# A change to a kernel

A Trainium2 kernel in Tile for eight cores. Each change is traced through the code before it is run; then its result is given, and at the end why.

## The inputs

From the reference program:

~~~python
kernel_name = 'mk_prb_d1_jaxref_r8_792660'
~~~

The reference program's inputs, by name, type and shape, before any split over the cores:

~~~text
L0_attn_resid: bfloat16 [4, 1024, 256]
L0_attn_norm_w: bfloat16 [256]
L0_attn_skip_w: bfloat16 [512, 256]
L0_attn_in_w: bfloat16 [512, 256]
L0_attn_conv_w: bfloat16 [512, 4]
L0_attn_conv_b: bfloat16 [512]
L0_attn_wd1: bfloat16 [128, 512]
L0_attn_wd2: bfloat16 [512, 128]
L0_attn_wd2_b: bfloat16 [512]
L0_attn_wB: bfloat16 [16, 512]
L0_attn_wC: bfloat16 [16, 512]
L0_attn_A_log: bfloat16 [512, 16]
L0_attn_W_D: bfloat16 [512]
L0_attn_out_w: bfloat16 [256, 512]
L0_ffn_Wr: bfloat16 [256, 8]
L0_ffn_W1: bfloat16 [8, 256, 512]
L0_ffn_V1: bfloat16 [8, 256, 512]
L0_ffn_W2: bfloat16 [8, 512, 256]
~~~

## The kernel

This version passes the check below.

~~~python
import concourse.bass as bass
import concourse.tile as tile
from concourse import mybir
from concourse.libnrt import PhysicalAddress, get_dma_mask_from_physical, logical_to_physical_core_id
F32 = mybir.dt.float32
BF16 = mybir.dt.bfloat16
U32 = mybir.dt.uint32
I32 = mybir.dt.int32
ACT = mybir.ActivationFunctionType
ALU = mybir.AluOpType
AX = mybir.AxisListType
ET = mybir.EngineType
L = 1024
D = 256
E = 512
EH = 256
N = 16
NE = 8
FF = 512
EPS = 1e-5
CHUNKS = [(0, 256), (256, 512), (768, 256)]
NCH = len(CHUNKS)
NG = 4
NB = 15
def input_shard_spec():
    return {
        "L0_attn_resid": (("core_a", "core_b"), None, None),
        "L0_attn_skip_w": ("hbm", None),
        "L0_attn_wd2": ("hbm", None),
        "L0_attn_wd2_b": ("hbm",),
        "L0_attn_A_log": ("hbm", None),
        "L0_attn_W_D": ("hbm",),
    }
def kernel(tc, ins, outs):
    from contextlib import ExitStack
    with ExitStack() as st:
        _body(tc, ins, outs, st)
def _body(tc, ins, outs, st):
    nc = tc.nc
    out = outs[0]
    x_in = ins["L0_attn_resid"]
    pid = nc.partition_id()
    j = pid % 2
    def pool(name, bufs=1):
        return st.enter_context(tc.sbuf_pool(name=name, bufs=bufs))
    def psum(name, bufs):
        return st.enter_context(tc.psum_pool(name=name, bufs=bufs))
    cp = pool("const")
    sm = pool("small", 1)
    dap = pool("dap", 8)
    hp = pool("hp", 4)
    hpp = pool("hpp", 4)
    mp = pool("moe", 3)
    slp = pool("slp", 5)
    wep = pool("wep", 4)
    cbp = pool("cbp", 5)
    dgp = pool("dgp", 5)
    dr = st.enter_context(tc.tile_pool(name="dram", bufs=1, space=bass.MemoryType.DRAM))
    ps_mm = psum("psmm", 4)
    ps_b = psum("psb", 2)
    ps_y = psum("psy", 1)
    yrecv = [cp.tile([128, 2, n // 2], BF16, name=f"yrecv{c}") for c, (t0, n) in enumerate(CHUNKS)]
    gath = [dr.tile([8, n // 2, D], BF16, name=f"gath{c}") for c, (t0, n) in enumerate(CHUNKS)]
    ident = cp.tile([128, 128], BF16, name="ident")
    zero = cp.tile([128, 512], BF16, name="zero")
    nc.vector.memset(zero[:], 0.0)
    nc.gpsimd.memset(ident[:], 1.0)
    nc.gpsimd.affine_select(out=ident[:], in_=ident[:], compare_op=ALU.is_equal, fill=0.0,
                            base=0, pattern=[[-1, 128]], channel_multiplier=1)
    for c, (t0, n) in enumerate(CHUNKS):
        nc.gpsimd.dma_start(out=gath[c][:].rearrange("r (i p) d -> p r i d", p=128).rearrange("p r i d -> p (r i) d"),
                            in_=zero[:, 0:D].unsqueeze(1).to_broadcast([128, n // 32, D]))
    cc = st.enter_context(tc.collective(
        replica_groups=[list(range(8))],
        shared_outs=[t[:] for t in yrecv] + [t[:] for t in gath],
        sems=2 * NCH))
    st.enter_context(tc.manual_schedule(engines={ET.PE, ET.Activation, ET.DVE}))
    def ctile(shape, dt, name):
        return cp.tile(shape, dt, name=name)
    dma = nc.sync.dma_start
    adma = nc.scalar.dma_start
    xa = ctile([128, 8, D], BF16, "xa")
    xv = x_in[0].rearrange("(i p) d -> p i d", p=128)
    inw = ctile([128, 4, D], BF16, "inw")
    nw = ctile([128, 2], BF16, "nw")
    cw = ctile([128, 4, 4], BF16, "cw")
    alog = ctile([128, 2, N], BF16, "alog")
    cb = ctile([128, 4], BF16, "cb")
    wd1 = ctile([128, E], BF16, "wd1")
    wbc = ctile([32, E], BF16, "wbc")
    wd2 = ctile([128, 2, 128], BF16, "wd2")
    wd2b = ctile([128, 2], BF16, "wd2b")
    skw = ctile([128, 2, D], BF16, "skw")
    wD = ctile([128, 2], BF16, "wD")
    xo = ctile([128, 4, D], BF16, "xo")
    wr = ctile([128, 2, NE], BF16, "wr")
    outw = ctile([128, 2, E], BF16, "outw")
    dma(out=xa[:, 0:2, :], in_=xv[:, 0:2, :])
    adma(out=inw[:], in_=ins["L0_attn_in_w"].rearrange("(i p) d -> p i d", p=128))
    dma(out=nw[:], in_=ins["L0_attn_norm_w"].rearrange("(k p) -> p k", p=128))
    adma(out=cw[:], in_=ins["L0_attn_conv_w"].rearrange("(i p) k -> p i k", p=128))
    dma(out=xa[:, 2:8, :], in_=xv[:, 2:8, :])
    adma(out=alog[:], in_=ins["L0_attn_A_log"].rearrange("(i p) n -> p i n", p=128))
    dma(out=wd1[:], in_=ins["L0_attn_wd1"][:, :])
    dma(out=wbc[0:16, :], in_=ins["L0_attn_wB"][:, :])
    dma(out=wbc[16:32, :], in_=ins["L0_attn_wC"][:, :])
    dma(out=wd2[:], in_=ins["L0_attn_wd2"].rearrange("(i p) r -> p i r", p=128))
    dma(out=cb[:], in_=ins["L0_attn_conv_b"].rearrange("(i p) -> p i", p=128))
    dma(out=wd2b[:], in_=ins["L0_attn_wd2_b"].rearrange("(i p) -> p i", p=128))
    for c, (t0, n) in enumerate(CHUNKS):
        k = n // 256
        i0 = t0 // 256
        dma(out=xo[:, i0:i0 + k, :],
            in_=x_in[0, bass.ds(j * (n // 2) + t0, n // 2), :].rearrange("(i p) d -> p i d", p=128))
    dma(out=skw[:], in_=ins["L0_attn_skip_w"].rearrange("(i p) d -> p i d", p=128))
    dma(out=wD[:], in_=ins["L0_attn_W_D"].rearrange("(i p) -> p i", p=128))
    dma(out=wr[:], in_=ins["L0_ffn_Wr"].rearrange("(k p) e -> p k e", p=128))
    dma(out=outw[:], in_=ins["L0_attn_out_w"].rearrange("(i p) e -> p i e", p=128))
    irep = ctile([128, 128, NG], BF16, "irep")
    nc.gpsimd.memset(irep[:], 1.0)
    nc.gpsimd.affine_select(out=irep[:], in_=irep[:], compare_op=ALU.is_equal, fill=0.0,
                            base=0, pattern=[[-1, 128], [0, NG]], channel_multiplier=1)
    ones = ctile([128, 128], BF16, "ones")
    nc.vector.memset(ones[:], 1.0)
    epsb = ctile([128, 1], F32, "epsb")
    nc.vector.memset(epsb[:], EPS)
    eps2b = ctile([128, 1], F32, "eps2b")
    nc.vector.memset(eps2b[:], EPS * EPS)
    iota8 = ctile([128, 4, 8], F32, "iota8")
    for e in range(8):
        nc.gpsimd.memset(iota8[:, :, e:e + 1], float(e))
    thr = ctile([128, NE, 4], F32, "thr")
    for k in range(4):
        nc.gpsimd.memset(thr[:, :, k:k + 1], 128.0 * k + 0.5)
    iob = ctile([1, NB, NE], F32, "iob")
    for k in range(NB):
        nc.gpsimd.memset(iob[:, k:k + 1, :], k + 0.5)
    tri = ctile([128, 128], BF16, "tri")
    nc.gpsimd.memset(tri[:], 1.0)
    nc.gpsimd.affine_select(out=tri[:], in_=tri[:], compare_op=ALU.is_gt, fill=0.0,
                            base=0, pattern=[[1, 128]], channel_multiplier=-1)
    xs_d = dr.tile([NB * 128, D], BF16, name="xs_d")
    y_d = dr.tile([NB * 128, D], BF16, name="y_d")
    fill = nc.gpsimd.dma_start(out=xs_d[:].rearrange("(b p) d -> p b d", p=128),
                        in_=zero[:, 0:D].unsqueeze(1).to_broadcast([128, NB, D]))
    xin = ctile([128, 4, 3 + L], BF16, "xin")
    nc.gpsimd.memset(xin[:, :, 0:3], 0.0)
    rot = {"k": 0, "seq": [(ps_mm, "mm")] * 4 + [(ps_y, "py1")]}
    def banks(*seq):
        rot["seq"] = list(seq)
    def bank():
        rot["k"] += 1
        return rot["seq"][rot["k"] % len(rot["seq"])]
    def mm512():
        p, tag = bank()
        return p.tile([128, 512], F32, name="mm", tag=tag)
    def mmb():
        p, tag = bank()
        return p.tile([128, 1024], BF16, name="mmb", tag=tag)
    pw = ps_y.tile([128, 512], F32, name="pw", tag="py0")
    def warm(k):
        for _ in range(k):
            nc.tensor.matmul(pw[:], lhsT=zero[:, 0:128], rhs=zero[:], start=True, stop=True)
    warm(9)
    negA = ctile([128, 2, N], F32, "negA")
    def prep_negA():
        nc.scalar.activation(negA[:], alog[:], ACT.Exp)
        nc.vector.tensor_scalar(negA[:], negA[:], -1.0, None, op0=ALU.mult)
    mva = ctile([128, 8, 2], F32, "mva")
    s12 = ctile([128, 8], F32, "s12")
    rnT = ctile([128, 2, L], BF16, "rnT")
    rn = xa
    def stats(mv, xt, i):
        stt = sm.tile([128, nc.vector.BN_STATS_DIM], F32, name=f"bnst{i % 2}")
        nc.vector.bn_stats(stt[:], xt[:, i, :])
        nc.vector.bn_aggr(mv[:, i, :], stt[:])
    def front_stats(b0, b1):
        for i in range(b0, b1):
            stats(mva, xa, i)
    def front_sd(b0, b1):
        nc.scalar.activation(s12[:, b0:b1], mva[:, b0:b1, 1], ACT.Sqrt, bias=eps2b[:], scale=1.0 + EPS)
        nc.vector.reciprocal(s12[:, b0:b1], s12[:, b0:b1])
    def front_rn(b0, b1):
        for i in range(b0, b1):
            nc.vector.tensor_scalar(rn[:, i, :], xa[:, i, :], mva[:, i, 0:1], s12[:, i:i + 1],
                                    op0=ALU.subtract, op1=ALU.mult)
    def front_ln_b(b0, b1):
        pt = mmb()
        w = (b1 - b0) * 128
        for kk in range(2):
            for i in range(b0, b1):
                o = kk * w + (i - b0) * 128
                nc.tensor.transpose(pt[:, o:o + 128], rn[:, i, kk * 128:(kk + 1) * 128], ident[:])
        src = pt[:, 0:2 * w].rearrange("p (k t) -> p k t", k=2)
        if b0 in (0, 2):
            nc.vector.tensor_copy(rnT[:, :, b0 * 128:b1 * 128], src)
        else:
            nc.scalar.copy(rnT[:, :, b0 * 128:b1 * 128], src)
    nwf = ctile([128, 2], F32, "nwf")
    nc.vector.tensor_copy(nwf[:], nw[:])
    cbf = ctile([128, 4], F32, "cbf")
    wd2bf = ctile([128, 2], F32, "wd2bf")
    inwT = ctile([128, 2, E], BF16, "inwT")
    skwT = ctile([128, 2, EH], BF16, "skwT")
    dcw = ctile([128, 4, 4, 128], BF16, "dcw")
    wd1T = ctile([128, 4, 128], BF16, "wd1T")
    wbcT = ctile([128, 4, 32], BF16, "wbcT")
    wd2T = ctile([128, EH], BF16, "wd2T")
    dwD = ctile([128, 2, 128], BF16, "dwD")
    def prep_inw():
        for kk in range(2):
            pt = mmb()
            for i in range(4):
                nc.tensor.transpose(pt[:, i * 128:(i + 1) * 128], inw[:, i, kk * 128:(kk + 1) * 128], ident[:])
            if kk == 0:
                nc.scalar.activation(inwT[:, kk, :], pt[:, 0:512], ACT.Copy, scale=nwf[:, kk:kk + 1])
            else:
                nc.vector.tensor_scalar(inwT[:, kk, :], pt[:, 0:512], nwf[:, kk:kk + 1], None, op0=ALU.mult)
    def prep_dcw():
        for i in range(4):
            nc.gpsimd.affine_select(out=dcw[:, i, :, :], in_=cw[:, i, :].unsqueeze(2).to_broadcast([128, 4, 128]),
                                    compare_op=ALU.is_equal, fill=0.0, base=0, pattern=[[0, 4], [-1, 128]], channel_multiplier=1)
    def prep_wd():
        nc.vector.tensor_copy(cbf[:], cb[:])
        pt = mmb()
        for i in range(4):
            nc.tensor.transpose(pt[:, i * 128:(i + 1) * 128], wd1[:, i * 128:(i + 1) * 128], ident[:])
            nc.tensor.transpose(pt[:, 512 + i * 32:512 + (i + 1) * 32], wbc[:, i * 128:(i + 1) * 128], ident[0:32, 0:32])
        nc.vector.tensor_copy(wd1T[:].rearrange("p i r -> p (i r)"), pt[:, 0:512])
        nc.vector.tensor_copy(wbcT[:].rearrange("p i r -> p (i r)"), pt[:, 512:640])
        pt = mmb()
        for i in range(2):
            nc.tensor.transpose(pt[:, i * 128:(i + 1) * 128], wd2[:, i, :], ident[:])
        nc.vector.tensor_copy(wd2T[:], pt[:, 0:256])
        nc.vector.tensor_copy(wd2bf[:], wd2b[:])
        nc.gpsimd.affine_select(out=dwD[:], in_=wD[:].unsqueeze(2).to_broadcast([128, 2, 128]),
                                compare_op=ALU.is_equal, fill=0.0, base=0, pattern=[[0, 2], [-1, 128]], channel_multiplier=1)
    def prep_skip():
        pt = mmb()
        for kk in range(2):
            for i in range(2):
                nc.tensor.transpose(pt[:, (2 * kk + i) * 128:(2 * kk + i + 1) * 128],
                                    skw[:, i, kk * 128:(kk + 1) * 128], ident[:])
        for kk in range(2):
            nc.vector.tensor_scalar(skwT[:, kk, :], pt[:, kk * 256:256 + kk * 256], nwf[:, kk:kk + 1], None, op0=ALU.mult)
    carry = ctile([128, N, 2], F32, "carry")
    cdram = dr.tile([N, L], BF16, name="cdram")
    ctt = ctile([16, 512], BF16, "ctt")
    class Front:
        pass
    ft = {}
    def ftile(c, shape, dt, name):
        key = (name, c % 2)
        if key not in ft:
            ft[key] = pool(f"ft_{name}{c % 2}")
        return ft[key].tile(shape, dt, name=f"{name}{c % 2}")
    def front_steps(c):
        t0, n = CHUNKS[c]
        nb = n // 128
        fr = Front()
        fr.c = c
        steps = []
        def alloc():
            fr.xc = ftile(c, [128, 4, n], BF16, "xc")
            fr.g = ftile(c, [128, 2, n], BF16, "g")
            fr.r = ftile(c, [128, n], BF16, "r")
            fr.dl = ftile(c, [128, 2, n], F32, "dl")
            fr.ct = ctt[:, 0:n]
            fr.cbc = []
            fr.dg = []
            fr.bn = ftile(c, [128, nb, N], BF16, "bn")
            fr.u = ftile(c, [128, 2, n], BF16, "u")
            fr.uT = ftile(c, [128, nb, EH], BF16, "uT")
        def inproj(i):
            if i == 0:
                alloc()
            p = mm512()
            for kk in range(2):
                nc.tensor.matmul(p[:, 0:n], lhsT=inwT[:, kk, i * 128:(i + 1) * 128], rhs=rnT[:, kk, t0:t0 + n],
                                 start=kk == 0, stop=kk == 1)
            if c == 0 and i % 2 == 0:
                nc.vector.tensor_copy(xin[:, i, 3 + t0:3 + t0 + n], p[:, 0:n])
            else:
                nc.scalar.copy(xin[:, i, 3 + t0:3 + t0 + n], p[:, 0:n])
        def conv(i):
            p = mm512()
            for k in range(4):
                nc.tensor.matmul(p[:, 0:n], lhsT=dcw[:, i, k, :], rhs=xin[:, i, t0 + k:t0 + k + n],
                                 start=k == 0, stop=k == 3)
            nc.scalar.activation(fr.xc[:, i, :], p[:, 0:n], ACT.Silu, bias=cbf[:, i:i + 1])
        def skip(i):
            p = mm512()
            for kk in range(2):
                nc.tensor.matmul(p[:, 0:n], lhsT=skwT[:, kk, i * 128:(i + 1) * 128], rhs=rnT[:, kk, t0:t0 + n],
                                 start=kk == 0, stop=kk == 1)
            nc.scalar.activation(fr.g[:, i, :], p[:, 0:n], ACT.Silu)
        def rproj():
            p = mm512()
            for i in range(4):
                nc.tensor.matmul(p[:, 0:n], lhsT=wd1T[:, i, :], rhs=fr.xc[:, i, :], start=i == 0, stop=i == 3)
            nc.vector.tensor_copy(fr.r[:], p[:, 0:n])
        def cproj():
            p = mm512()
            for i in range(4):
                nc.tensor.matmul(p[0:16, 0:n], lhsT=wbcT[:, i, 16:32], rhs=fr.xc[:, i, :], start=i == 0, stop=i == 3)
            nc.vector.tensor_copy(fr.ct, p[0:16, 0:n])
            dma(out=cdram[:, t0:t0 + n], in_=fr.ct)
            for k in range(N // NG):
                t = cbp.tile([128, NG, n], BF16, name="cbc")
                dma(out=t[:], in_=cdram[k * NG:(k + 1) * NG, t0:t0 + n].unsqueeze(0).to_broadcast([128, NG, n]))
                fr.cbc.append(t)
        def bproj():
            p = mm512()
            for b in range(nb):
                for i in range(4):
                    nc.tensor.matmul(p[:, b * 16:(b + 1) * 16], lhsT=fr.xc[:, i, b * 128:(b + 1) * 128],
                                     rhs=wbcT[:, i, 0:16], start=i == 0, stop=i == 3)
            nc.vector.tensor_copy(fr.bn[:].rearrange("p b n -> p (b n)"), p[:, 0:nb * 16])
        def delta(i):
            p = mm512()
            nc.tensor.matmul(p[:, 0:n], lhsT=wd2T[:, i * 128:(i + 1) * 128], rhs=fr.r[:], start=True, stop=True)
            nc.scalar.activation(fr.dl[:, i, :], p[:, 0:n], ACT.Softplus, bias=wd2bf[:, i:i + 1])
        def umul():
            for i in range(2):
                nc.vector.tensor_mul(fr.u[:, i, :], fr.dl[:, i, :], fr.xc[:, bass.ds(j * 2 + i, 1), :].rearrange("p a t -> p (a t)"))
        def mkdg(k):
            t = dgp.tile([128, nb, 128, NG], BF16, name="dg")
            shp = [128, nb, 128, NG]
            nc.vector.tensor_tensor(t[:], irep[:].unsqueeze(1).to_broadcast(shp),
                                    fr.bn[:, :, k * NG:(k + 1) * NG].unsqueeze(2).to_broadcast(shp), op=ALU.mult)
            fr.dg.append(t)
        def utr():
            pt = mmb()
            for b in range(nb):
                for i in range(2):
                    nc.tensor.transpose(pt[:, b * 256 + i * 128:b * 256 + (i + 1) * 128],
                                        fr.u[:, i, b * 128:(b + 1) * 128], ident[:])
            if c == 0:
                nc.vector.tensor_copy(fr.uT[:].rearrange("p b e -> p (b e)"), pt[:, 0:nb * 256])
            else:
                nc.scalar.copy(fr.uT[:].rearrange("p b e -> p (b e)"), pt[:, 0:nb * 256])
        pre = [lambda i=i: inproj(i) for i in range(4)]
        silu = [lambda i=i: conv(i) for i in range(4)] + [lambda: skip(0), lambda: skip(1)]
        post = [rproj, lambda: delta(0), lambda: delta(1), cproj, bproj, lambda: mkdg(0), umul, utr]
        if c == 0:
            post = [rproj, bproj, lambda: mkdg(0), cproj, lambda: delta(0), lambda: delta(1), umul, utr]
        fr.mkdg = mkdg
        return fr, pre, silu, post
    y2s = [ctile([128, 2, 2, n // 2], BF16, f"y2_{c}") for c, (t0, n) in enumerate(CHUNKS)]
    class Scan:
        def __init__(self, fr, dve_q=()):
            self.fr = fr
            self.dve_q = dve_q
            self.das = {}
            self.next_exp = 0
            self.qs = {}
            self.pbs = {}
            self.acc_done = 0
            self.py = []
        def exps(self, upto):
            n = CHUNKS[self.fr.c][1]
            while self.next_exp <= min(upto, N - 1):
                p = self.next_exp
                for i in range(2):
                    if n == 512 or i == 0:
                        dat = dap.tile([128, 512], F32, name="da")
                    da = dat[:] if n == 512 else dat[:, i * n:(i + 1) * n]
                    nc.scalar.activation(da, self.fr.dl[:, i, :], ACT.Exp, scale=negA[:, i, p:p + 1])
                    self.das[p, i] = da
                self.next_exp += 1
        def dbx(self, k):
            if k in self.pbs or k >= 2 * N:
                return
            fr = self.fr
            n = CHUNKS[fr.c][1]
            p = k // 2
            pb = ps_b.tile([128, 512], F32, name="pb")
            for o, kk in ((0, k),) if n == 512 else ((0, 2 * p), (n, 2 * p + 1)):
                i = kk % 2
                for b in range(n // 128):
                    nc.tensor.matmul(pb[:, o + b * 128:o + (b + 1) * 128], lhsT=fr.uT[:, b, i * 128:(i + 1) * 128],
                                     rhs=fr.dg[p // NG][:, b, :, p % NG], start=True, stop=True)
                self.pbs[kk] = pb[:, o:o + n]
        def scan(self, k):
            fr = self.fr
            c = fr.c
            n = CHUNKS[c][1]
            p, i = k // 2, k % 2
            if i == 0:
                self.h = hpp.tile([128, 2, n], BF16, name="h")
            da = self.das.pop((p, i))
            nc.vector.tensor_tensor_scan(self.h[:, i, :], da, self.pbs[k],
                                         0.0 if c == 0 else carry[:, p, i:i + 1], ALU.mult, ALU.add)
            if i == 1:
                if p % NG == 1 and p // NG + 1 < N // NG:
                    fr.mkdg(p // NG + 1)
                h = self.h
                q = hp.tile([128, 2, n], BF16, name="q")
                eng = nc.vector if p in self.dve_q else nc.gpsimd
                eng.tensor_tensor(q[:], h[:], fr.cbc[p // NG][:, p % NG:p % NG + 1, :].to_broadcast([128, 2, n]), op=ALU.mult)
                if c < NCH - 1:
                    nc.gpsimd.tensor_copy(carry[:, p, :], h[:, :, n - 1])
                self.qs[p] = q
        def accum(self, upto):
            fr = self.fr
            n = CHUNKS[fr.c][1]
            xo_ = [fr.xc[:, bass.ds(j * 2 + i, 1), :].rearrange("p a t -> p (a t)") for i in range(2)]
            while self.acc_done <= min(upto, N - 1):
                p = self.acc_done
                last = p == N - 1
                if p == 0:
                    if n == 512:
                        ys = [ps_y.tile([128, 512], F32, name="py", tag=f"py{i}") for i in range(2)]
                        self.py = [y[:] for y in ys]
                        for i in range(2):
                            nc.tensor.matmul(self.py[i], lhsT=dwD[:, i, :], rhs=xo_[i], start=True, stop=False)
                    else:
                        y = ps_y.tile([128, 512], F32, name="py", tag="py0")
                        self.py = [y[:, 0:n], y[:, n:2 * n], y[:]]
                        nc.tensor.matmul(y[:], lhsT=zero[:, 0:128], rhs=zero[:], start=True, stop=False)
                        for i in range(2):
                            nc.tensor.matmul(self.py[i], lhsT=dwD[:, i, :], rhs=xo_[i], start=False, stop=False)
                q = self.qs.pop(p)
                if n == 512:
                    for i in range(2):
                        nc.tensor.matmul(self.py[i], lhsT=ident[:], rhs=q[:, i, :], start=False, stop=last)
                else:
                    nc.tensor.matmul(self.py[2], lhsT=ident[:], rhs=q[:].rearrange("p i t -> p (i t)"), start=False, stop=last)
                if last:
                    for i in range(2):
                        nc.vector.tensor_tensor(y2s[fr.c][:, :, i, :], self.py[i].rearrange("p (h t) -> p h t", h=2),
                                                fr.g[:, i, :].rearrange("p (h t) -> p h t", h=2), op=ALU.mult)
                self.acc_done += 1
    res = ctile([128, 4, D], F32, "res")
    wts = ctile([128, 2, 4], F32, "wts")
    posu = ctile([128, 4, 2], I32, "posu")
    blk = ctile([1, NB], I32, "blk")
    xn = ctile([128, 4, D], BF16, "xn")
    mvo = ctile([128, 4, 2], F32, "mvo")
    s1o = ctile([128, 4], F32, "s1o")
    onesf = ctile([128, NE], F32, "onesf")
    nc.gpsimd.memset(onesf[:], 1.0)
    def moe_ln():
        for o, k, n in ((0, 1, 1), (2, 2, 2), (6, 1, 1)):
            d = {0: 0, 2: 1, 6: 3}[o]
            nc.vector.tensor_copy(mvo[:, d:d + n, :], mva[:, bass.ds(j * k + o, n), :])
        nc.scalar.activation(s1o[:], mvo[:, :, 1], ACT.Sqrt, bias=epsb[:])
        nc.vector.reciprocal(s1o[:], s1o[:])
    xrT = inw[:].rearrange("p (k i) d -> p k (i d)", k=2)
    lg = ctile([128, 4, NE], F32, "lg")
    ex = ctile([128, 4, NE], F32, "ex")
    scattered = []
    def after(a, b):
        tc.add_manual_dep(a.ins, b.ins.name, mybir.DependencyInfo(mybir.DependencyClass.Sync, mybir.DependencyReason.DATA),
                          reason="rows written at run-time places")
    def moe_units():
        mv, s1 = mvo, s1o
        bc = [128, 4, NE]
        t_ = {k: sm.tile([128, 4, NE], F32, name=k) for k in ("lgt", "ng", "m8", "idf", "ka", "kb", "ta", "tb", "pos")}
        idx = sm.tile([128, 4, 8], U32, name="idx")
        s_ = {k: sm.tile([128, 4], F32, name=k) for k in ("a1", "b1", "mx", "sums")}
        hot = sm.tile([128, 4, NE], BF16, name="hot")
        pr = sm.tile([128, 5, NE], F32, name="pr")
        gt = sm.tile([128, NE, 4], F32, name="gt")
        nbl = sm.tile([128, NE], F32, name="nbl")
        bend = sm.tile([128, NE], F32, name="bend")
        bst = sm.tile([128, NE], F32, name="bst")
        posf = sm.tile([128, 4, 2], F32, name="posf")
        ge = sm.tile([1, NB, NE], F32, name="ge")
        blf = sm.tile([1, NB], F32, name="blf")
        pc = sm.tile([128, 5, NE], F32, name="pc")
        v = nc.vector
        def tr(dst, src, eng):
            pt = mmb()
            for kk in range(2):
                for i in range(4):
                    nc.tensor.transpose(pt[:, kk * 512 + i * 128:kk * 512 + (i + 1) * 128],
                                        src[:, i, kk * 128:(kk + 1) * 128], ident[:])
            eng(dst, pt[:].rearrange("p (k t) -> p k t", k=2))
        def u_xn():
            for i in range(4):
                nc.gpsimd.tensor_scalar(xn[:, i, :], xo[:, i, :], mv[:, i, 0:1], s1[:, i:i + 1],
                                        op0=ALU.subtract, op1=ALU.mult)
        def u_res():
            v.tensor_scalar(s_["a1"][:], s1[:], 1.0, None, op0=ALU.add)
            v.tensor_mul(s_["b1"][:], mv[:, :, 0], s1[:])
            v.tensor_scalar(s_["b1"][:], s_["b1"][:], -1.0, None, op0=ALU.mult)
            for i in range(4):
                nc.gpsimd.tensor_scalar(res[:, i, :], xo[:, i, :], s_["a1"][:, i:i + 1], s_["b1"][:, i:i + 1],
                                        op0=ALU.mult, op1=ALU.add)
        def u_logits():
            p = mm512()
            for kk in range(2):
                nc.tensor.matmul(p[:, 32:40], lhsT=ones[:], rhs=wr[:, kk, :], start=kk == 0, stop=kk == 1)
            for i in range(4):
                for kk in range(2):
                    nc.tensor.matmul(p[:, i * 8:(i + 1) * 8], lhsT=xrT[:, kk, i * 128:(i + 1) * 128], rhs=wr[:, kk, :],
                                     start=kk == 0, stop=kk == 1)
            v.tensor_copy(pc[:].rearrange("p a e -> p (a e)"), p[:, 0:40])
        def maxes():
            for i in range(4):
                v.max(t_["m8"][:, i, :], t_["ng"][:, i, :])
        def idxs():
            for i in range(4):
                v.max_index(idx[:, i, :], t_["m8"][:, i, :], t_["ng"][:, i, :])
        def onehots():
            v.tensor_tensor(t_["ka"][:], iota8[:], t_["idf"][:, :, 0:1].to_broadcast(bc), op=ALU.is_equal)
            v.tensor_tensor(t_["kb"][:], iota8[:], t_["idf"][:, :, 1:2].to_broadcast(bc), op=ALU.is_equal)
        def ranks():
            p = mm512()
            for i in range(5):
                k = min(i, 3) + (i < 4)
                for a in range(k if i < 4 else 4):
                    nc.tensor.matmul(p[:, i * 8:(i + 1) * 8], lhsT=tri[:] if a == i else ones[:], rhs=hot[:, a, :],
                                     start=a == 0, stop=a == (k if i < 4 else 4) - 1)
            v.tensor_copy(pr[:].rearrange("p a e -> p (a e)"), p[:, 0:40])
        def scatter():
            for k in range(2):
                for i in range(4):
                    d = nc.gpsimd.indirect_dma_start(out=xs_d[:], out_offset=bass.IndirectOffsetOnAxis(ap=posu[:, i, k:k + 1], axis=0),
                                                     in_=xn[:, i, :], in_offset=None)
                    for o in scattered:
                        tc.declare_no_dep(d.ins, o.ins, reason="different rows")
                    after(d, fill)
                    scattered.append(d)
        return [
            u_xn, lambda: tr(xrT, xo, v.tensor_copy), u_logits, u_res,
            lambda: v.tensor_tensor(t_["lgt"][:], pc[:, 4:5, :].to_broadcast(bc), mv[:, :, 0:1].to_broadcast(bc), op=ALU.mult),
            lambda: v.tensor_sub(t_["lgt"][:], pc[:, 0:4, :], t_["lgt"][:]),
            lambda: v.tensor_tensor(lg[:], t_["lgt"][:], s1[:].unsqueeze(2).to_broadcast(bc), op=ALU.mult),
            lambda: v.reduce_max(s_["mx"][:], lg[:], axis=AX.X),
            lambda: v.tensor_sub(lg[:], lg[:], s_["mx"][:].unsqueeze(2).to_broadcast(bc)),
            lambda: nc.scalar.activation(ex[:], lg[:], ACT.Exp),
            lambda: v.tensor_scalar(t_["ng"][:], ex[:], -1.0, None, op0=ALU.mult),
            maxes, idxs,
            lambda: v.tensor_copy(t_["idf"][:], idx[:]),
            onehots,
            lambda: v.tensor_add(hot[:], t_["ka"][:], t_["kb"][:]),
            ranks,
            lambda: v.tensor_tensor(gt[:], pr[:, 4, :].unsqueeze(2).to_broadcast([128, NE, 4]), thr[:], op=ALU.is_gt),
            lambda: v.reduce_sum(nbl[:], gt[:], axis=AX.X),
            lambda: v.tensor_tensor_scan(bend[:], onesf[:], nbl[:], 0.0, ALU.mult, ALU.add),
            lambda: v.tensor_sub(bst[:], bend[:], nbl[:]),
            lambda: v.scalar_tensor_tensor(t_["pos"][:], bst[:].unsqueeze(1).to_broadcast(bc), 128.0, pr[:, 0:4, :],
                                           op0=ALU.mult, op1=ALU.add),
            lambda: v.tensor_mul(t_["ta"][:], t_["ka"][:], t_["pos"][:]),
            lambda: v.tensor_mul(t_["tb"][:], t_["kb"][:], t_["pos"][:]),
            lambda: v.reduce_sum(posf[:, :, 0], t_["ta"][:], axis=AX.X),
            lambda: v.reduce_sum(posf[:, :, 1], t_["tb"][:], axis=AX.X),
            lambda: (v.tensor_copy(posu[:], posf[:]), scatter()),
            lambda: v.tensor_tensor(ge[:], iob[:], bend[0:1, :].unsqueeze(1).to_broadcast([1, NB, NE]), op=ALU.is_gt),
            lambda: v.reduce_sum(blf[:], ge[:], axis=AX.X),
            lambda: v.tensor_scalar(blk[:], blf[:], float(NE - 1), None, op0=ALU.min),
            lambda: v.tensor_mul(t_["ta"][:], t_["ka"][:], ex[:]),
            lambda: v.tensor_mul(t_["tb"][:], t_["kb"][:], ex[:]),
            lambda: v.reduce_sum(wts[:, 0, :], t_["ta"][:], axis=AX.X),
            lambda: v.reduce_sum(wts[:, 1, :], t_["tb"][:], axis=AX.X),
            lambda: v.tensor_add(s_["sums"][:], wts[:, 0, :], wts[:, 1, :]),
            lambda: v.reciprocal(s_["sums"][:], s_["sums"][:]),
            lambda: v.tensor_mul(wts[:], wts[:], s_["sums"][:].unsqueeze(1).to_broadcast([128, 2, 4])),
        ]
    xT = ctile([128, NB, 2, 128], BF16, "xT")
    yg = ctile([128, 4, 2, D], BF16, "yg")
    pd = {}
    def gather_in(g):
        k = min(4, NB - 4 * g)
        xsb = mp.tile([128, 4, D], BF16, name="xsb")
        def load():
            d = dma(out=xsb[:, 0:k, :], in_=xs_d[g * 512:g * 512 + k * 128, :].rearrange("(b p) d -> p b d", p=128))
            for o in scattered:
                after(d, o)
        def tr():
            pt = mmb()
            for b in range(k):
                for kk in range(2):
                    o = b * 256 + kk * 128
                    nc.tensor.transpose(pt[:, o:o + 128], xsb[:, b, kk * 128:(kk + 1) * 128], ident[:])
            nc.scalar.copy(xT[:, 4 * g:4 * g + k, :, :].rearrange("p b k t -> p (b k t)"), pt[:, 0:k * 256])
        return load, tr
    class Block:
        def __init__(self, b):
            self.b = b
            self.k = min(2, NB - (b - b % 2))
        def load_up(self):
            self.e = e = nc.sync.value_load(blk[0:1, self.b:self.b + 1], min_val=0, max_val=NE - 1)
            self.w1 = wep.tile([128, 2, FF], BF16, name="w1")
            dma(out=self.w1[:], in_=ins["L0_ffn_W1"][bass.ds(e, 1)].rearrange("e (k p) f -> p (e k) f", p=128))
        def load_gate(self):
            self.v1 = wep.tile([128, 2, FF], BF16, name="v1")
            dma(out=self.v1[:], in_=ins["L0_ffn_V1"][bass.ds(self.e, 1)].rearrange("e (k p) f -> p (e k) f", p=128))
        def load_down(self):
            self.w2 = wep.tile([128, 4, D], BF16, name="w2")
            dma(out=self.w2[:], in_=ins["L0_ffn_W2"][bass.ds(self.e, 1)].rearrange("e (k p) d -> p (e k) d", p=128))
        def load(self):
            self.load_up()
            self.load_gate()
            self.load_down()
        def ahead(self):
            return B[self.b + 4:self.b + 5]
        def mms(self, w):
            p = mm512()
            for f in range(4):
                for kk in range(2):
                    nc.tensor.matmul(p[:, f * 128:(f + 1) * 128], lhsT=w[:, kk, f * 128:(f + 1) * 128],
                                     rhs=xT[:, self.b, kk, :], start=kk == 0, stop=kk == 1)
            return p
        def up(self):
            p = self.mms(self.w1)
            self.sl = slp.tile([128, 512], BF16, name="sl")
            nc.scalar.activation(self.sl[:], p[:], ACT.Silu)
            for n in self.ahead():
                n.load_up()
        def gate_a(self):
            self.p2 = self.mms(self.v1)
            for n in self.ahead():
                n.load_gate()
        def gate_b(self):
            self.hid = mp.tile([128, 512], BF16, name="hid")
            nc.vector.tensor_tensor(self.hid[:], self.p2[:], self.sl[:], op=ALU.mult)
        def down(self):
            b = self.b
            if b % 2 == 0:
                pd[0] = mm512()
            o = b % 2 * 256
            for f in range(4):
                nc.tensor.matmul(pd[0][:, o:o + D], lhsT=self.hid[:, f * 128:(f + 1) * 128], rhs=self.w2[:, f, :],
                                 start=f == 0, stop=f == 3)
            for n in self.ahead():
                n.load_down()
            if b % 2 == self.k - 1:
                k = self.k
                b0 = b - k + 1
                ysb = mp.tile([128, 2, D], BF16, name="ysb")
                nc.scalar.copy(ysb[:, 0:k, :].rearrange("p b d -> p (b d)"), pd[0][:, 0:k * D])
                dma(out=y_d[b0 * 128:(b + 1) * 128, :].rearrange("(b p) d -> p b d", p=128), in_=ysb[:, 0:k, :])
    def gather_out(i):
        for k in range(2):
            nc.gpsimd.indirect_dma_start(out=yg[:, i, k, :], out_offset=None, in_=y_d[:],
                                         in_offset=bass.IndirectOffsetOnAxis(ap=posu[:, i, k:k + 1], axis=0))
    def combine(i):
        for k in range(2):
            nc.vector.scalar_tensor_tensor(res[:, i, :], yg[:, i, k, :], wts[:, k, i:i + 1], res[:, i, :],
                                           op0=ALU.mult, op1=ALU.add)
    outwT = ctile([128, 4, D], BF16, "outwT")
    def outw_prep():
        pt = mmb()
        for i in range(4):
            for dd in range(2):
                nc.tensor.transpose(pt[:, i * 256 + dd * 128:i * 256 + (dd + 1) * 128],
                                    outw[:, dd, i * 128:(i + 1) * 128], ident[:])
        nc.vector.tensor_copy(outwT[:].rearrange("p i d -> p (i d)"), pt[:])
    fins = [ctile([128, n // 256, D], BF16, f"fin{c}") for c, (t0, n) in enumerate(CHUNKS)]
    def final(c, t):
        t0, n = CHUNKS[c]
        p = mm512()
        for i in range(2):
            nc.tensor.matmul(p[:, 0:D], lhsT=y2s[c][:, bass.ds(j, 1), i, t * 128:(t + 1) * 128].rearrange("p a t -> p (a t)"),
                             rhs=outwT[:, bass.ds(j * 2 + i, 1), :].rearrange("p a d -> p (a d)"), start=i == 0, stop=False)
        for i in range(2):
            nc.tensor.matmul(p[:, 0:D], lhsT=yrecv[c][:, i, t * 128:(t + 1) * 128],
                             rhs=outwT[:, bass.ds(j * -2 + (2 + i), 1), :].rearrange("p a d -> p (a d)"),
                             start=False, stop=i == 1)
        nc.vector.tensor_add(fins[c][:, t, :], p[:, 0:D], res[:, t0 // 256 + t, :])
    def place(arm, r):
        base = arm.logical - arm.logical % 8
        ph = logical_to_physical_core_id(base + r, arm.node_id_4, trn_type="TRN2")
        pa = PhysicalAddress.from_phys(ph)
        return pa.pnc, arm.pa.rid, get_dma_mask_from_physical(int(arm) % 128, ph)
    def exchange_y(c):
        for arm in tc.SwitchCoreId([ET.Pool], n=256):
            me = arm.logical % 8
            pnc, rid, mask = place(arm, me ^ 1)
            cc.remote_dma(yrecv[c][:], y2s[c][:, 1 - me % 2, :, :], remote_sem=cc.sems[c], pid=pnc, routing_id=rid,
                          dma_engine_mask=mask)
    def recv_y(c):
        cc.wait_inc(cc.sems[c], 16, acquire=[yrecv[c][:]])
    def send_final(cs):
        for arm in tc.SwitchCoreId([ET.Pool], n=256):
            me = arm.logical % 8
            pnc, rid, mask = place(arm, 0)
            tot = sum(bin(get_dma_mask_from_physical(
                logical_to_physical_core_id(arm.logical - me + r, arm.node_id_4, trn_type="TRN2"), int(arm) % 128)).count("1")
                for r in range(8))
            for c in cs:
                cc.remote_dma(gath[c][me].rearrange("(i p) d -> p i d", p=128), fins[c][:], remote_sem=cc.sems[NCH + c], pid=pnc, routing_id=rid,
                              dma_engine_mask=mask)
            if me == 0:
                for c in cs:
                    cc.wait_inc(cc.sems[NCH + c], tot, acquire=[gath[c][:]])
        for c in cs:
            t0, n = CHUNKS[c]
            q = n // 128
            dma(out=out[:, t0:t0 + n, :].rearrange("b (p q) d -> b p (q d)", q=q),
                in_=gath[c][:].rearrange("(b r) (p q) d -> b (r p) (q d)", r=2, q=q))
    def emit(steps):
        for s in steps:
            s()
    def run(sc, plan, windows, depth, lag=2):
        at = {}
        for lo, step, units in plan:
            for k, u in enumerate(units):
                at.setdefault(min(int(lo + k * step + 1e-6), 2 * N - 1), []).append(u)
        for s in range(2 * N):
            if not any(a < s < b for a, b in windows):
                sc.exps(s // 2 + depth)
            mine = at.get(s, [])
            first = mine[0] if mine and isinstance(mine[0], tuple) else None
            if first:
                first[0]()
            sc.dbx(s)
            sc.dbx(s + 1)
            sc.scan(s)
            for u in mine:
                if isinstance(u, tuple):
                    if u is not first:
                        u[0]()
                    u[1]()
                else:
                    u()
            if s % 2 == 1:
                sc.accum(s // 2 - lag)
    front_stats(0, 2)
    front_sd(0, 2)
    front_rn(0, 2)
    prep_negA()
    prep_inw()
    warm(2)
    front_stats(2, 4)
    front_ln_b(0, 2)
    prep_dcw()
    fr0, pre, silu, post = front_steps(0)
    fr1, pre1, silu1, post1 = front_steps(1)
    mu = moe_units()
    emit(pre)
    front_stats(4, 8)
    front_sd(2, 8)
    moe_ln()
    prep_wd()
    emit(silu[:4])
    front_rn(2, 6)
    emit(post[:6])
    front_ln_b(2, 4)
    front_ln_b(4, 6)
    emit(pre1[:2])
    prep_skip()
    emit(post[6:])
    sc0 = Scan(fr0)
    sc0.exps(3)
    front_rn(6, 8)
    emit(mu[:2])
    outw_prep()
    B = [Block(b) for b in range(NB)]
    G = [gather_in(g) for g in range(4)]
    def ups(*bs):
        return [B[b].up for b in bs]
    def gates(*bs):
        return [(B[b].gate_a, B[b].gate_b) for b in bs]
    def downs(*bs):
        return [B[b].down for b in bs]
    def loads(*bs):
        return [B[b].load for b in bs]
    sc1 = Scan(fr1)
    run(sc0, [
        (0, 2, pre1[2:]),
        (0, 0.8, mu[2:]),
        (10, 1, silu[4:] + silu1),
        (18, 1, post1[:3]),
        (20, 1, [post1[6], post1[7], post1[4], post1[5], post1[3]]),
        (28, 1, loads(0, 1, 2, 3)),
        (30, 1, [lambda: sc1.exps(1)]),
    ], [(10, 21)], 7)
    fr2, pre2, silu2, post2 = front_steps(2)
    banks((ps_mm, "mm"))
    sc2 = Scan(fr2, (2, 4, 14, 15))
    run(sc1, [
        (0, 1, [G[0][0], G[1][0]]),
        (2, 1, [lambda: sc0.accum(15), lambda: exchange_y(0)]),
        (4, 1, [G[0][1], G[2][0], G[1][1], G[3][0]]),
        (5, 1, ups(0, 1, 2, 3, 4)),
        (7, 1, gates(0, 1, 2, 3, 4)),
        (9, 1, downs(0, 1, 2, 3, 4)),
        (12, 1, [lambda: recv_y(0), lambda: front_ln_b(6, 8)] + pre2),
        (13, 1, [G[2][1]]),
        (14, 1, ups(5, 6, 7, 8, 9)),
        (15, 1, gates(5, 6, 7, 8, 9)),
        (17, 1, downs(5, 6, 7, 8, 9)),
        (21, 1, [G[3][1]]),
        (22, 1, silu2),
        (22, 1, ups(10, 11, 12, 13, 14)),
        (23, 1, gates(10, 11, 12, 13, 14)),
        (25, 1, downs(10, 11, 12, 13, 14)),
        (28, 0.5, post2[:3] + post2[6:] + post2[4:6] + post2[3:4]),
    ], [(5, 10), (14, 19), (22, 28)], 3)
    sc2.exps(1)
    banks((ps_mm, "mm"), (ps_mm, "mm"), (ps_mm, "mm"), (ps_mm, "mm"), (ps_y, "py1"))
    run(sc2, [
        (0, 1, [lambda i=i: gather_out(i) for i in range(4)]),
        (2, 1, [lambda: sc1.accum(15), lambda: exchange_y(1)]),
        (8, 1, [lambda i=i: combine(i) for i in range(4)]),
        (9, 1, [lambda: final(0, 0)]),
        (12, 1, [lambda: recv_y(1)]),
        (13, 1, [lambda: final(1, 0), lambda: final(1, 1), lambda: send_final([0, 1])]),
    ], [], 7)
    sc2.accum(15)
    exchange_y(2)
    recv_y(2)
    final(2, 0)
    send_final([2])
~~~

## The check

Each version is built for the chip and then run in the instruction-level simulator with its race detector on. The run must end, and the outputs must be finite and agree with the reference within bounds. A version can fail by a data race, a semaphore race, a deadlock, NaN or inf, wrong values, a read of memory that it has not written, or a refusal by the build. The simulator fills memory that was never written with NaN and refuses most reads of bytes that still belong to an earlier tile. Tile gives a tile its slot at its first write; tiles of one tag take their slots in the order in which the code first writes them, while other ready work may be reordered; a deadlock over slots is found when the kernel is built. The race detector takes semaphore waits and drains, with what follows from them, as order. Queue order serves between TensorE's matmuls and transposes, except in the row-tile case below; on another engine it does not order a compute instruction's write after an earlier compute instruction's read, whatever the distance. It also counts as data races, when nothing orders them, two engines on one PSUM bank and 32-partition quadrant, reads included; two matmuls from different row tiles of one tiling mode into one bank and quadrant; and two Pool instructions in which different Q7 cores both read or both write the same 16 partitions, the cores being counted from each operand's start partition. A wait on an engine's compute instruction covers its earlier compute instructions. Most reads of SBUF or PSUM bytes last written under another tensor's name are refused, padding included.

## Change 1, to the kernel above

~~~diff
--- before.py
+++ after.py
@@ -56,8 +56,8 @@
     cbp = pool("cbp", 5)
     dgp = pool("dgp", 5)
     dr = st.enter_context(tc.tile_pool(name="dram", bufs=1, space=bass.MemoryType.DRAM))
-    ps_mm = psum("psmm", 4)
-    ps_b = psum("psb", 2)
+    ps_mm = psum("psmm", 3)
+    ps_b = psum("psb", 3)
     ps_y = psum("psy", 1)
     yrecv = [cp.tile([128, 2, n // 2], BF16, name=f"yrecv{c}") for c, (t0, n) in enumerate(CHUNKS)]
     gath = [dr.tile([8, n // 2, D], BF16, name=f"gath{c}") for c, (t0, n) in enumerate(CHUNKS)]
@@ -145,7 +145,7 @@
                         in_=zero[:, 0:D].unsqueeze(1).to_broadcast([128, NB, D]))
     xin = ctile([128, 4, 3 + L], BF16, "xin")
     nc.gpsimd.memset(xin[:, :, 0:3], 0.0)
-    rot = {"k": 0, "seq": [(ps_mm, "mm")] * 4 + [(ps_y, "py1")]}
+    rot = {"k": 0, "seq": [(ps_mm, "mm")] * 3 + [(ps_y, "py1")]}
     def banks(*seq):
         rot["seq"] = list(seq)
     def bank():
@@ -479,7 +479,7 @@
             eng(dst, pt[:].rearrange("p (k t) -> p k t", k=2))
         def u_xn():
             for i in range(4):
-                nc.gpsimd.tensor_scalar(xn[:, i, :], xo[:, i, :], mv[:, i, 0:1], s1[:, i:i + 1],
+                v.tensor_scalar(xn[:, i, :], xo[:, i, :], mv[:, i, 0:1], s1[:, i:i + 1],
                                         op0=ALU.subtract, op1=ALU.mult)
         def u_res():
             v.tensor_scalar(s_["a1"][:], s1[:], 1.0, None, op0=ALU.add)
@@ -514,17 +514,15 @@
                     nc.tensor.matmul(p[:, i * 8:(i + 1) * 8], lhsT=tri[:] if a == i else ones[:], rhs=hot[:, a, :],
                                      start=a == 0, stop=a == (k if i < 4 else 4) - 1)
             v.tensor_copy(pr[:].rearrange("p a e -> p (a e)"), p[:, 0:40])
-        def scatter():
-            for k in range(2):
-                for i in range(4):
-                    d = nc.gpsimd.indirect_dma_start(out=xs_d[:], out_offset=bass.IndirectOffsetOnAxis(ap=posu[:, i, k:k + 1], axis=0),
-                                                     in_=xn[:, i, :], in_offset=None)
-                    for o in scattered:
-                        tc.declare_no_dep(d.ins, o.ins, reason="different rows")
-                    after(d, fill)
-                    scattered.append(d)
+        def scatter(i, k):
+            d = nc.gpsimd.indirect_dma_start(out=xs_d[:], out_offset=bass.IndirectOffsetOnAxis(ap=posu[:, i, k:k + 1], axis=0),
+                                             in_=xn[:, i, :], in_offset=None)
+            for o in scattered:
+                tc.declare_no_dep(d.ins, o.ins, reason="different rows")
+            after(d, fill)
+            scattered.append(d)
         return [
-            u_xn, lambda: tr(xrT, xo, v.tensor_copy), u_logits, u_res,
+            u_xn, lambda: tr(xrT, xo, v.tensor_copy), u_logits,
             lambda: v.tensor_tensor(t_["lgt"][:], pc[:, 4:5, :].to_broadcast(bc), mv[:, :, 0:1].to_broadcast(bc), op=ALU.mult),
             lambda: v.tensor_sub(t_["lgt"][:], pc[:, 0:4, :], t_["lgt"][:]),
             lambda: v.tensor_tensor(lg[:], t_["lgt"][:], s1[:].unsqueeze(2).to_broadcast(bc), op=ALU.mult),
@@ -547,7 +545,7 @@
             lambda: v.tensor_mul(t_["tb"][:], t_["kb"][:], t_["pos"][:]),
             lambda: v.reduce_sum(posf[:, :, 0], t_["ta"][:], axis=AX.X),
             lambda: v.reduce_sum(posf[:, :, 1], t_["tb"][:], axis=AX.X),
-            lambda: (v.tensor_copy(posu[:], posf[:]), scatter()),
+            lambda: v.tensor_copy(posu[:], posf[:]),
             lambda: v.tensor_tensor(ge[:], iob[:], bend[0:1, :].unsqueeze(1).to_broadcast([1, NB, NE]), op=ALU.is_gt),
             lambda: v.reduce_sum(blf[:], ge[:], axis=AX.X),
             lambda: v.tensor_scalar(blk[:], blf[:], float(NE - 1), None, op0=ALU.min),
@@ -558,10 +556,9 @@
             lambda: v.tensor_add(s_["sums"][:], wts[:, 0, :], wts[:, 1, :]),
             lambda: v.reciprocal(s_["sums"][:], s_["sums"][:]),
             lambda: v.tensor_mul(wts[:], wts[:], s_["sums"][:].unsqueeze(1).to_broadcast([128, 2, 4])),
-        ]
+        ], [lambda i=i, k=k: scatter(i, k) for k in range(2) for i in range(4)], u_res
     xT = ctile([128, NB, 2, 128], BF16, "xT")
     yg = ctile([128, 4, 2, D], BF16, "yg")
-    pd = {}
     def gather_in(g):
         k = min(4, NB - 4 * g)
         xsb = mp.tile([128, 4, D], BF16, name="xsb")
@@ -580,7 +577,6 @@
     class Block:
         def __init__(self, b):
             self.b = b
-            self.k = min(2, NB - (b - b % 2))
         def load_up(self):
             self.e = e = nc.sync.value_load(blk[0:1, self.b:self.b + 1], min_val=0, max_val=NE - 1)
             self.w1 = wep.tile([128, 2, FF], BF16, name="w1")
@@ -619,20 +615,15 @@
             nc.vector.tensor_tensor(self.hid[:], self.p2[:], self.sl[:], op=ALU.mult)
         def down(self):
             b = self.b
-            if b % 2 == 0:
-                pd[0] = mm512()
-            o = b % 2 * 256
+            p = mm512()
             for f in range(4):
-                nc.tensor.matmul(pd[0][:, o:o + D], lhsT=self.hid[:, f * 128:(f + 1) * 128], rhs=self.w2[:, f, :],
+                nc.tensor.matmul(p[:, 0:D], lhsT=self.hid[:, f * 128:(f + 1) * 128], rhs=self.w2[:, f, :],
                                  start=f == 0, stop=f == 3)
             for n in self.ahead():
                 n.load_down()
-            if b % 2 == self.k - 1:
-                k = self.k
-                b0 = b - k + 1
-                ysb = mp.tile([128, 2, D], BF16, name="ysb")
-                nc.scalar.copy(ysb[:, 0:k, :].rearrange("p b d -> p (b d)"), pd[0][:, 0:k * D])
-                dma(out=y_d[b0 * 128:(b + 1) * 128, :].rearrange("(b p) d -> p b d", p=128), in_=ysb[:, 0:k, :])
+            ysb = mp.tile([128, D], BF16, name="ysb")
+            nc.scalar.copy(ysb[:], p[:, 0:D])
+            dma(out=y_d[b * 128:(b + 1) * 128, :], in_=ysb[:])
     def gather_out(i):
         for k in range(2):
             nc.gpsimd.indirect_dma_start(out=yg[:, i, k, :], out_offset=None, in_=y_d[:],
@@ -707,8 +698,8 @@
             first = mine[0] if mine and isinstance(mine[0], tuple) else None
             if first:
                 first[0]()
-            sc.dbx(s)
-            sc.dbx(s + 1)
+            for k in range(3):
+                sc.dbx(s + k)
             sc.scan(s)
             for u in mine:
                 if isinstance(u, tuple):
@@ -730,7 +721,7 @@
     prep_dcw()
     fr0, pre, silu, post = front_steps(0)
     fr1, pre1, silu1, post1 = front_steps(1)
-    mu = moe_units()
+    mu, scat, u_res = moe_units()
     emit(pre)
     front_stats(4, 8)
     front_sd(2, 8)
@@ -744,7 +735,7 @@
     emit(pre1[:2])
     prep_skip()
     emit(post[6:])
-    sc0 = Scan(fr0)
+    sc0 = Scan(fr0, (9, 11, 13))
     sc0.exps(3)
     front_rn(6, 8)
     emit(mu[:2])
@@ -760,12 +751,15 @@
     def loads(*bs):
         return [B[b].load for b in bs]
     sc1 = Scan(fr1)
+    NP = len(mu) - 11
     run(sc0, [
         (0, 2, pre1[2:]),
-        (0, 0.8, mu[2:]),
+        (0, 0.8, mu[2:NP]),
         (10, 1, silu[4:] + silu1),
         (18, 1, post1[:3]),
         (20, 1, [post1[6], post1[7], post1[4], post1[5], post1[3]]),
+        (20, 1, scat),
+        (22, 0.8, mu[NP:]),
         (28, 1, loads(0, 1, 2, 3)),
         (30, 1, [lambda: sc1.exps(1)]),
     ], [(10, 21)], 7)
@@ -775,7 +769,7 @@
     run(sc1, [
         (0, 1, [G[0][0], G[1][0]]),
         (2, 1, [lambda: sc0.accum(15), lambda: exchange_y(0)]),
-        (4, 1, [G[0][1], G[2][0], G[1][1], G[3][0]]),
+        (4, 1, [G[0][1], G[2][0], G[1][1], G[3][0], u_res]),
         (5, 1, ups(0, 1, 2, 3, 4)),
         (7, 1, gates(0, 1, 2, 3, 4)),
         (9, 1, downs(0, 1, 2, 3, 4)),
@@ -792,7 +786,7 @@
         (28, 0.5, post2[:3] + post2[6:] + post2[4:6] + post2[3:4]),
     ], [(5, 10), (14, 19), (22, 28)], 3)
     sc2.exps(1)
-    banks((ps_mm, "mm"), (ps_mm, "mm"), (ps_mm, "mm"), (ps_mm, "mm"), (ps_y, "py1"))
+    banks((ps_mm, "mm"), (ps_mm, "mm"), (ps_mm, "mm"), (ps_y, "py1"))
     run(sc2, [
         (0, 1, [lambda i=i: gather_out(i) for i in range(4)]),
         (2, 1, [lambda: sc1.accum(15), lambda: exchange_y(1)]),
~~~

### Trace

1. The hunks in order.
 - PSUM pools: `psmm` goes from 4 to 3 bufs and `psb` from 2 to 3; `psy` is unchanged.
 - `rot`: the rotation is three `mm` entries plus `py1`.
 - `u_xn`: the four writes of `xn` move from Pool to DVE.
 - `scatter` becomes `scatter(i, k)`, one indirect DMA per call, reading `posu[:, i, k:k + 1]` and `xn`.
 - The unit list loses `u_res`, the `posu` unit loses its `scatter()` call, and three values are returned.
 - `pd`, `self.k` and paired `down` go; each `down` takes its own bank and a [128, D] `ysb`.
 - `run` calls `dbx` for s, s+1 and s+2.
 - `moe_units()` is unpacked into `mu, scat, u_res`.
 - `sc0` gets `dve_q` (9, 11, 13).
 - The first plan splits `mu` at `NP = len(mu) - 11` and places `scat`.
 - `u_res` moves into the second plan.
 - The last `banks` call has three `mm` entries.

2. PSUM space. `mm` takes 3 banks, `pb` takes 3, and `py0` and `py1` take one each: 3 + 3 + 2 = 8 banks of 2 KiB, which is what the Trainium skill's PSUM page gives per partition. The sum equals the old 4 + 2 + 2.

3. Can three `mm` slots lock up? The only `mm` tile held over other work is `self.p2`, from `gate_a` to `gate_b`. When the tuple is `first`, `gate_a` runs before `dbx`, and `gate_b` is the first unit after `sc.scan(s)`, so no other `mm512()` comes between. Otherwise `u[0]()` and `u[1]()` run back to back. Every other `mm` tile is written and then evacuated inside its own function, and `down` no longer keeps `pd[0]` across steps. At most one tile is pending when a next one is written, so three slots do.

4. Can three `pb` slots lock up? For n = 512 (`sc1`): at s = 0 tiles 0, 1 and 2 are written before scan(0). At s = 1 tile 3 reuses the slot of tile 0, which scan(0) has read. At s = 16 tile 18 takes the slot of tile 15, scanned at s = 15. At s = 30, k = 32 returns through `k >= 2 * N`. For n = 256 a tile covers both k of one p, so two are live. No write is traced ahead of the reader that frees its slot.

5. Does the deeper `dbx` outrun `fr.dg`? k = 8 is reached at s = 6 with p = 4, so `fr.dg[1]`. `mkdg(1)` is called inside scan(3), where p = 1 and i = 1. Likewise k = 24 at s = 22 needs `dg[3]`, made in scan(19). The index exists each time, and `mkdg(0)` is in `post`.

6. `u_xn` on DVE: `xo` and `xn` are bf16 in SBUF, with [128, 1] fp32 scalars from `mvo` and `s1o`. Two pointer scalars must share a dtype, and both are F32. `moe_ln()` is emitted before `emit(mu[:2])`, so both scalars are written earlier. Legal.

7. `down` and `y_d`: `ysb` is [128, 256] bf16, and the DMA writes rows b*128 to (b+1)*128. For b = 0, 7 and 14 these are 0–127, 896–1023 and 1792–1919, with NB*128 = 1920. All rows get written, with nothing beyond. `gather_out` is traced later, in the run of `sc2`.

8. Moved `u_res`: entry 4 of the list at `(4, 1, ...)`, so s = 8 of `sc1`. It writes `res`; the first readers are `combine` at s = 8 of `sc2`. `mvo`, `s1o` and `xo` are still intact. Closed by the later trace position of `(8, 1, [lambda i=i: combine(i)...])`.

9. The split of `mu`. Question: does `posu` get written before the first `scat`? Index the list: 0 `u_xn`, 1 `tr`, 2 `u_logits`, 3–5 `lgt`, `lgt`, `lg`, 6 `mx`, 7 `lg`, 8 `ex`, 9 `ng`, 10 `maxes`, 11 `idxs`, 12 `idf`, 13 `onehots`, 14 `hot`, 15 `ranks`, 16 `gt`, 17 `nbl`, 18 `bend`, 19 `bst`, 20 `pos`, 21 `ta`, 22 `tb`, 23 and 24 the two `posf` reductions, 25 `v.tensor_copy(posu[:], posf[:])`. After it: 26 `ge`, 27 `blf`, 28 `blk`, 29 `ta`, 30 `tb`, 31 and 32 `wts`, 33 `sums`, 34 reciprocal, 35 `wts`. That is 36 units, ten after `posu`. So `NP` = 36 − 11 = 25, and `mu[2:NP]` is units 2 to 24. Unit 25, the only writer of `posu`, falls into `mu[NP:]`.

10. Steps of the plan. `(0, 0.8, mu[2:NP])` has 23 units; the last lands at int(17.6) = 17. `(20, 1, scat)` puts scatters at s = 20 to 27: (i=0,k=0) at 20, (1,0) at 21, (2,0) at 22, up to (3,1) at 27. `(22, 0.8, mu[NP:])` puts the `posu` copy at s = 22, and as `scat` is listed first in the plan, it is appended after scat[2] there. So the scatters for i = 0, 1, 2 with k = 0 are traced before `posu` is written.

11. Could another line close this? `posu = ctile([128, 4, 2], I32, "posu")` only names the tile; no memset or other write of `posu` appears. Tile derives dependencies from trace order, so those three scatters get no RAW edge on the copy; the copy instead comes after them as a WAR writer. `after(d, fill)` orders them only against the zero fill of `xs_d`. Pool being outside the manual schedule does not reverse a traced read and a later write. The offsets of the first scatter are therefore never-written bytes, on every schedule and all cores.

12. Remaining places. `blk` is unit 28, at int(24.4) = 24, ahead of `loads` at 28. `wts` ends at s = 30, before `combine`. `dve_q` (9, 11, 13) puts products on DVE with SBUF operands, legal. `gather_in` loads come after all eight entries of `scattered` exist.

13. Forecast. One fault stands, and it is certain: scatter (0,0) at s = 20 uses `posu` as row offsets two steps before its only write. The failure expected is a read of unwritten memory; a refusal while building, because the tile has no slot yet, is the lesser alternative. Wild row offsets or wrong rows would only come after that read.

Verdict before the run: it reads memory that it has not written, or goes out of bounds (chance of passing: 3 in 100).

### Result

The version read memory that it had not written, or went out of bounds.

~~~text
concourse.bass_interp.WorkerFailure: Worker process crashed during simulation: 1 (exit code 1), 2 (exit code 1), 3 (exit code 1), 4 (exit code 1), 5 (exit code 1), 6 (exit code 1), 7 (exit code 1), 8 (exit code 1)
Worker 1 raised RuntimeError: Attempt to read data for sbuf tensor posu_275 (id: 56) accessed memory that's uninitialized
(The other workers' errors are in this exception's `raised`, and on stderr.)
~~~

## Trying a fix

Steps 9 to 11 found this fault: `posu_275 (id: 56)` in Worker 1's message is the `posu` tile that scatters read from s = 20, while `NP` = 25 leaves its copy for s = 22. The cut must fall one unit later, so `NP` has to be 26.

~~~diff
--- before.py
+++ after.py
@@ -752,5 +752,5 @@
         return [B[b].load for b in bs]
     sc1 = Scan(fr1)
-    NP = len(mu) - 11
+    NP = len(mu) - 10
     run(sc0, [
         (0, 2, pre1[2:]),
~~~

With `NP` = 26, `mu[2:NP]` has 24 units and the `posu` copy lands at int(18.4) = 18, before the first scatter at 20. The rest moves earlier: `blk` to 23, the last `wts` unit to 29, both ahead of their readers. No space total changes. The remaining risk is a second fault hidden by the first, in the three `mm` slots, the deeper `dbx` or the unpaired `down`; their recount shows none. Chance of passing: 90 in 100.

The patched version passed the check.

The passing run confirms that one line cures the fault: with `NP` = 26 the `posu` copy comes at step 18, two steps before the first scatter. The value 26 is the smallest that does so, not the only one that could: with a later cut the copy still comes at step 18, though no later cut was run. The patch gives up nothing of the change, and the printed lines show no other place to mend. The three `mm` slots, the deeper `dbx` and the unpaired `down` passed only together, none tested alone, and the patched version was not run on a chip.

## Why change 1 failed

The deciding rule is Tile's: dependencies follow program order, so a read issued before the write gets no wait on it. Within one step, `run` issues units in the order of the plan's entries. Before the change, the copy and `scatter()` sat in one unit, which protected them.

On a chip the three DMAs would use stale offsets: harm, not run.

The trace in hindsight. The forecast was right. Steps 9 and 10 decided it and hold, and step 11 ruled out another writer of `posu`. The result settles step 13's alternative: the build did not refuse the kernel for lack of a slot; the simulator refused the read. The wild row offsets that step 13 puts after that read were not run. No step rested on left-out lines. Step 11 took the missing edge from Tile's tracking of accesses in program order; the message agrees, and so does the patched version, which passed with only the cut moved.

To carry over. When a unit list is cut by a count from its end and its parts are placed by step, count the units to find which side of the cut each writer falls on, then compare its step, and the order of plan entries within that step, with each reader.
